# A change to a kernel

A Trainium2 kernel in raw Bass. Each change is traced through the code before it is run; then its result is given, and at the end why.

## The inputs

From the reference program:

~~~python
kernel_name = 'mk_conv_preact_d4_conv_nchw512_r2_dc5b54'
~~~

The reference program's inputs, by name, type and shape:

~~~text
x: float32 [32, 256, 28, 28]
L0_conv_gate_w: float32 [8, 256]
L0_conv_gate_b: float32 [8]
L0_conv_expert_w: float32 [8, 256, 256]
L1_conv_dw_w: float32 [256, 1, 3, 3]
L1_conv_dw_b: float32 [256]
L1_conv_bn1_g: float32 [256]
L1_conv_bn1_b: float32 [256]
L1_conv_bn1_m: float32 [256]
L1_conv_bn1_v: float32 [256]
L1_conv_pw_w: float32 [256, 256, 1, 1]
L1_conv_pw_b: float32 [256]
L1_conv_bn2_g: float32 [256]
L1_conv_bn2_b: float32 [256]
L1_conv_bn2_m: float32 [256]
L1_conv_bn2_v: float32 [256]
L2_conv_Wqkv: float32 [256, 768]
L2_conv_bqkv: float32 [768]
L2_conv_Wln: float32 [256, 256]
L2_conv_bln: float32 [256]
~~~

## The kernel

This version passes the check below. Parts that the changes do not touch are left out, as marked.

~~~python
from contextlib import ExitStack
import concourse.bass as bass
from concourse import mybir
ALU = mybir.AluOpType
ACT = mybir.ActivationFunctionType
F32 = mybir.dt.float32
F32R = mybir.dt.float32r
BF16 = mybir.dt.bfloat16
AX = mybir.AxisListType
P = 128
IMAGES = 32
C = 256
J = C // P
H = W = 28
HW = H * W
HALF = HW // 2
EXPERTS = 8
GROUP = C // 32
TAPS = 9
PH, PW = H + 2, W + 2
TOK = 112
M = HW // TOK
BOX_STEPS = 4
MIX_SLOTS = 4
UNROLL = 2
STAGES = 7
PARAMS = ["dw_b", "pw_b", "b_ln", "b_v", "bn1_g", "bn1_b", "bn1_m", "bn1_v", "bn2_g", "bn2_b", "bn2_m", "bn2_v"]
GN_EPS = 1e-5
BN_EPS = 1e-5
DW_THRESH = 4.0
PW_THRESH = 0.001
DIV_EPS = 1e-7
NORM_EPS = 1e-12
GN_SQ, GN_VAR, GN_R, GN_DONE = 1, 2, 3, 4
class Image:
    def __init__(self, pair, offset):
        self.pair, self.offset = pair, offset
    def __sub__(self, n):
        return Image(self.pair, self.offset - n)
    def __add__(self, n):
        return Image(self.pair, self.offset + n)
# ... lines 42 to 46 left out
    def odd(self):
        return self.offset % 2
    @property
    def active(self):
        return self.pair is not None or 0 <= self.offset < IMAGES
    @property
    def first(self):
        return self.pair is None and self.offset == 0
    @property
    def started(self):
        return self.pair is not None or self.offset >= 0
class Count:
    def __init__(self, sem, per=1):
        self.sem, self.per = sem, per
    def at(self, image, count=None):
        return image.times(self.per, self.per if count is None else count)
class DmaCount:
    def __init__(self, sems):
        self.sems = sems
    def of(self, image):
        return self.sems[image.odd]
    def at(self, image):
        turn = 16 * (image.offset // 2 + 1)
        return turn if image.pair is None else image.pair * 16 + turn
def build(nc, x, gate_wT, gate_b, expert_wT, dw_w, channel_params, pw_wT, w_qk, b_qk, w_vT, w_ln, group_mean, ident, out):
    with ExitStack() as ctx:
        def sb(name, shape, dt=F32):
            return ctx.enter_context(nc.sbuf_tensor(name, shape, dt))
        def sem(name):
            return ctx.enter_context(nc.semaphore(name))
        def sig(name, per=1):
            return Count(sem(name), per)
# ... lines 79 to 90 left out
        ones = sb("ones", [P, P])
# ... lines 92 to 108 left out
        x2 = sb("x2", [P, 2, J, HW])
        xn2 = sb("xn2", [P, J, HW])
        xn2_parts = sb("xn2_parts", [P, 2, J, HW], F32R)
        q2 = sb("q2", [TOK, M, C])
        k2 = sb("k2", [TOK, M, C])
        junk = sb("junk", [P, M * C], BF16)
        ksq = sb("ksq", [TOK, 2, C])
        ksum = sb("ksum", [TOK, 2, C])
        xT = sb("xT", [TOK, M, C])
        kx_parts = sb("kx_parts", [P, 2, J, C], F32R)
        attn_parts = sb("attn_parts", [P, 2, J, C], F32R)
        qT_parts = sb("qT_parts", [P, 2, J, HW], F32R)
        x3 = sb("x3", [P, 2, J, HW])
        x3pad = sb("x3pad", [P, J, PH, PW])
# ... lines 123 to 144 left out
        hmax = sb("hmax", [P, J])
        hmask = sb("hmask", [P, J])
        ymax = sb("ymax", [P, J])
        ymask = sb("ymask", [P, J])
        qk_sum = sb("qk_sum", [TOK, 2, M])
        qk_rec = sb("qk_rec", [TOK, 2, M])
        q_nsq = sb("q_nsq", [TOK, M])
        q_norm = sb("q_norm", [TOK, M])
        q_alpha = sb("q_alpha", [TOK, 3, M])
        k_norm = sb("k_norm", [P, J])
        k_inv = sb("k_inv", [P, 2, J])
        k_row = sb("k_row", [1, C])
        conv_ps = ctx.enter_context(nc.psum_tensor("conv_ps", [P, 4, 512], F32))
        tile_ps = ctx.enter_context(nc.psum_tensor("tile_ps", [P, 3, 512], F32))
        small_ps = ctx.enter_context(nc.psum_tensor("small_ps", [P, 512], F32))
        held = {name: sem(f"held_{name}") for name in ("dve", "pool", "sp")}
        def hold(eng, name):
            eng.sem_inc(held[name], 1)
        gate_loaded = sem("gate_loaded")
# ... lines 164 to 194 left out
        xn2_ready = sig("xn2_ready", J)
        xn2_hi = sig("xn2_hi", J)
        xn2_lo = sig("xn2_lo", J)
        qk_mm = sig("qk_mm", M)
        q2_ready = sig("q2_ready", M)
        k2_ready = sig("k2_ready", M)
        rec_step = sig("rec_step", 2)
        kn_ready = sig("kn_ready", M)
        q4_ready = sig("q4_ready", M)
        q_root = sig("q_root")
        alpha_step = sig("alpha_step", 3)
        qa_ready = sig("qa_ready", M)
        ksum_step = sig("ksum_step", 3 * M - 2)
        xT_mm = sig("xT_mm", 4)
        xT_ready = sig("xT_ready", 4)
        kx_mm = sig("kx_mm")
        kx_hi = sig("kx_hi")
        kx_lo = sig("kx_lo")
        ksum_mm = sig("ksum_mm")
        ksum_read = sig("ksum_read", 2)
        kinv_step = sig("kinv_step", 2)
        attn_w_mm = sig("attn_w_mm")
        attn_hi = sig("attn_hi", J)
        attn_lo = sig("attn_lo", J)
        qT_mm = sig("qT_mm", 4)
        qT_hi = sig("qT_hi", 4)
        qT_lo = sig("qT_lo", 4)
# ... lines 222 to 228 left out
        out_dram = out.rearrange("b (j p) h w -> b p j (h w)", p=P)
        def half(j):
            return slice(j * P, (j + 1) * P)
        def split(tile):
            return tile.rearrange("p (a n) -> p a n", a=2)
# ... lines 234 to 240 left out
        def conv_banks(j):
            return conv_ps[:, 2 * j:2 * j + 2, 0:HALF]
        def run(eng, step):
            first, last = 8, IMAGES - 2
            for t in range(-1, first):
                step(Image(None, t))
            with eng.Fori(first // UNROLL, last // UNROLL) as pair:
                for u in range(UNROLL):
                    step(Image(pair, u))
            for t in range(last, IMAGES + STAGES - 2):
                step(Image(None, t))
        PAIRS = [[2 * b, 2 * b + 1] if 2 * b + 1 < M else [2 * b] for b in range(4)]
        QUADS = [(j, ms) for j in range(J) for ms in ([0, 1, 2, 3], [4, 5, 6])]
        TAP_TURNS = [(0, 0)] + [turn for n in range(1, TAPS) for turn in ((0, n), (1, n - 1))] + [(1, TAPS - 1)]
# ... lines 255 to 270 left out
        GATE_LOADED, LOADED, EXPERTS_LOADED = 16 * len(gate_loads), 16 * len(loads), 16 * EXPERTS
        @block.sync
        def _(sp):
# ... lines 274 to 281 left out
            def step(t):
                Z, F = t + 1, t - 5
                if Z.active and (Z.pair is not None or Z.offset > 0):
                    if (Z - 2).active:
                        sp.wait_ge(x1_ready.sem, x1_ready.at(Z - 2))
                        hold(sp, "sp")
                    sp.dma_start(x0[:, Z.odd], x_dram[Z.times(1)]).then_inc(x_loaded.of(Z), 16)
                if F.active:
                    sp.wait_ge(x4_ready.sem, x4_ready.at(F))
                    sp.dma_start(out_dram[F.times(1)], x3[:, F.odd]).then_inc(stored.of(F), 16)
# ... lines 292 to 295 left out
        def _(pe):
            def setup():
                pe.wait_ge(w_loaded, LOADED)
                for i in range(J):
                    for d in range(J):
                        mm = nc.tensor.matmul(tile_ps[:, 0, i * C:(i + 1) * C], wvT_sb[:, d, half(i)],
                                              wln_sb[:, d, :], start=(d == 0), stop=(d == J - 1))
                mm.then_inc(setup_pe, 1)
                for o in range(J):
                    for d in range(J):
                        mm = nc.tensor.matmul(tile_ps[:, 1, o:o + 1], wln_sb[:, d, half(o)], bv_col[:, d:d + 1],
                                              start=(d == 0), stop=(d == J - 1))
                for d in range(J):
                    mm = nc.tensor.matmul(tile_ps[0:1, 2, 0:C], bv_col[:, d:d + 1], wln_sb[:, d, :],
                                          start=(d == 0), stop=(d == J - 1))
                mm.then_inc(setup_pe, 1)
            def setup_done():
                pe.wait_ge(setup_dve, SETUP_DVE)
                pe.wait_ge(bias_moved, 48)
            pe.wait_ge(gate_loaded, GATE_LOADED)
            pe.wait_ge(setup_pool, SETUP_POOL)
            def wait_free(*readers):
                for img, count, k in readers:
                    if img.active:
                        pe.wait_ge(count.sem, count.at(img, k))
                        return
            def group_means(Z, A, C_, E):
                if A.active:
                    pe.wait_ge(gate_step.sem, gate_step.at(A, 4))
                elif A.started:
                    pe.wait_ge(gn_read.sem, gn_read.at(A))
                if Z.active:
                    pe.wait_ge(gn_sums[0].sem, gn_sums[0].at(Z))
                for img, layer, made in ((A, 1, x1_ready), (C_, 2, x2_ready), (E, 3, x3_ready)):
                    if img.active:
                        pe.wait_ge(made.sem, made.at(img))
                        pe.wait_ge(gn_sums[layer].sem, gn_sums[layer].at(img))
                nc.tensor.matmul(small_ps[:, 0:16], gmean[:], gn_in[:].rearrange("p l n -> p (l n)"), start=True,
                                 stop=True).then_inc(gn_mm.sem, 1)
            def gate_logits(A):
                pe.wait_ge(gn_read.sem, gn_read.at(A))
                pe.wait_ge(gate_step.sem, gate_step.at(A, 3))
                for j in range(J):
                    mm = nc.tensor.matmul(small_ps[:, 0:EXPERTS], ones[:], gate_in[:, j, :], start=(j == 0),
                                          stop=(j == J - 1))
                mm.then_inc(gate_mm.sem, 1)
            def conv_tile(j, parts, first=True, last=True):
                for i, (wt, act) in enumerate(parts):
                    for a in range(2):
                        mm = nc.tensor.matmul(conv_ps[:, 2 * j + a, 0:HALF], wt[:, half(j)],
                                              act[:, a * HALF:(a + 1) * HALF],
                                              start=(first and i == 0), stop=(last and i == len(parts) - 1),
                                              skip_group_check=True)
                return mm
            def by_parts(wt, act):
                return [(wt[:, u, i, :], act[:, v, i, :]) for i in range(J) for u, v in ((0, 0), (0, 1), (1, 0))]
            def q_to_channels(E, banks):
                pe.wait_ge(qa_ready.sem, qa_ready.at(E))
                before = [[], [], [(E, kx_lo, 1)], [(E, qT_lo, 1)]]
                for n in banks:
                    j, ms = QUADS[n]
                    wait_free(*before[n])
                    for s, m in enumerate(ms):
                        mm = nc.tensor.transpose(tile_ps[:, QT_BANK[n], s * TOK:(s + 1) * TOK], q2[:, m, half(j)],
                                                 idn[0:TOK, 0:TOK])
                    mm.then_inc(qT_mm.sem, 1)
            def to_tokens(b, bank, source):
                for s, m in enumerate(PAIRS[b]):
                    for i in range(J):
                        mm = nc.tensor.transpose(tile_ps[0:TOK, bank, s * C + i * P:s * C + (i + 1) * P],
                                                 source[:, i, m * TOK:(m + 1) * TOK], idn[:])
                return mm
            def key_sums(E):
                wait_free((E, qT_lo, 2))
                pe.wait_ge(ksum_step.sem, ksum_step.at(E))
                bank = tile_ps[:, KSUM_BANK, :]
                nc.tensor.matmul(bank[0:1, 0:C], ones[0:TOK, 0:1], ksum[:, 0, :], start=True, stop=True)
                for c in range(J):
                    mm = nc.tensor.matmul(bank[:, C + c:C + c + 1], ksum[:, 1, half(c)], ones[0:TOK, 0:1],
                                          start=True, stop=True)
                mm.then_inc(ksum_mm.sem, 1)
            def attention_weights(E):
                wait_free((E, qT_lo, 3))
                pe.wait_ge(kx_lo.sem, kx_lo.at(E))
                pe.wait_ge(ksum_read.sem, ksum_read.at(E))
                for c in range(J):
                    dst = tile_ps[:, ATTN_BANK, c * C:(c + 1) * C]
                    nc.tensor.matmul(dst, k_row[:, half(c)], bv_ln[:], start=True, stop=False)
                    for i in range(J):
                        for u, v in ((0, 0), (0, 1), (1, 0)):
                            mm = nc.tensor.matmul(dst, kx_parts[:, u, i, half(c)], w_out[:, v, i, :], start=False,
                                                  stop=(i == J - 1 and u == 1))
                mm.then_inc(attn_w_mm.sem, 1)
            def value_out(B, D, E, F, j):
                wait_free((B, x1_ready, j + 1), (D, y_ready, j + 1), (F, x3_ready, j + 1))
                conv_tile(j, by_parts(w_out, xn2_parts), last=False).then_inc(value_mm.sem, 1)
            def attention_out(E, j):
                pe.wait_ge(attn_lo.sem, attn_lo.at(E))
                pe.wait_ge(qT_lo.sem, qT_lo.at(E))
                conv_tile(j, by_parts(attn_parts, qT_parts), first=False).then_inc(attn_mm.sem, 1)
            def pointwise(C_):
                pe.wait_ge(h_ready.sem, h_ready.at(C_))
                pe.wait_ge(pw_masked_ready.sem, pw_masked_ready.at(C_))
                for j in range(J):
                    wait_free((C_ - 2, x3_ready, j + 1), (C_ + 1, x1_ready, j + 1))
                    conv_tile(j, [(pw_masked[:, i, :], h[:, C_.odd, i, :]) for i in range(J)]).then_inc(pw_mm.sem, 1)
            def queries_keys(D):
                pe.wait_ge(xn2_lo.sem, xn2_lo.at(D))
                before = [[(D - 1, attn_lo, J)], [(D, xT_ready, 3)], [(D, xT_ready, 4)]
                          ] + [[(D, k2_ready, m - 2)] for m in range(3, M)]
                for m in range(M):
                    wait_free(*before[m])
                    bank = tile_ps[0:TOK, QK_BANK[m], :]
                    nc.tensor.matmul(bank, ones3[:], bqk3[:], start=True, stop=False)
                    for i in range(J):
                        for u, v in ((0, 0), (0, 1), (1, 0)):
                            mm = nc.tensor.matmul(bank, xn2_parts[:, u, i, m * TOK:(m + 1) * TOK], wqk[:, v, i, :],
                                                  start=False, stop=(i == J - 1 and u == 1))
                    mm.then_inc(qk_mm.sem, 1)
            def x2_to_tokens(D, E, banks):
                pe.wait_ge(xn2_ready.sem, xn2_ready.at(D))
                before = [[(E, qT_lo, 4)], [(E, ksum_read, 2)], [(D, xT_ready, 1)], [(D, xT_ready, 2)]]
                for b in banks:
                    wait_free(*before[b])
                    to_tokens(b, XT_BANK[b], xn2).then_inc(xT_mm.sem, 1)
            def mixed_conv(A):
                pe.wait_ge(xn0_ready.sem, xn0_ready.at(A))
                pe.wait_ge(mix_step.sem, mix_step.at(A))
                for j in range(J):
                    wait_free((A - 2, y_ready, j + 1), (A - 1, x1_ready, j + 1))
                    conv_tile(j, [(mixed[:, i * C:(i + 1) * C], xn0[:, i, :]) for i in range(J)]
                              ).then_inc(conv0_mm.sem, 1)
            def keys_x(D):
                pe.wait_ge(kn_ready.sem, kn_ready.at(D))
                pe.wait_ge(xT_ready.sem, xT_ready.at(D))
                for i in range(J):
                    for m in range(M):
                        mm = nc.tensor.matmul(tile_ps[:, KX_BANK, i * C:(i + 1) * C], xT[:, m, half(i)], k2[:, m, :],
                                              start=(m == 0), stop=(m == M - 1))
                mm.then_inc(kx_mm.sem, 1)
            def step(t):
                Z, A, B, C_, D, E, F = (t + 1 - n for n in range(STAGES))
                if E.active:
                    for j in range(J):
                        value_out(B, D, E, F, j)
                    q_to_channels(E, range(3))
                if A.active:
                    gate_logits(A)
                if t.first:
                    setup()
                if E.active:
                    q_to_channels(E, range(3, 4))
                    key_sums(E)
                if D.active:
                    x2_to_tokens(D, E, range(1))
                if E.active:
                    attention_weights(E)
                if D.active:
                    x2_to_tokens(D, E, range(1, 3))
                if E.active:
                    attention_out(E, 0)
                if D.active:
                    x2_to_tokens(D, E, range(3, 4))
                if E.active:
                    attention_out(E, 1)
                if D.active:
                    queries_keys(D)
                if C_.active:
                    pointwise(C_)
                if A.active:
                    mixed_conv(A)
                if t.first:
                    setup_done()
                if D.active:
                    keys_x(D)
                if t.pair is not None or t.offset < IMAGES + STAGES - 3:
                    group_means(Z, A, C_, E)
            run(pe, step)
        @block.vector
        def _(dve):
            setup = [0]
            def did(ins):
# ... lines 478 to 622 left out
            def box_sums(F, steps):
                for n in steps:
# ... lines 625 to 629 left out
                    dst, a, b = box_operands(0, n)
                    nc.vector.tensor_tensor(dst, a, b, ALU.add).then_inc(box_step[0].sem, 1)
            def make_x4(F):
                for j in range(J):
                    dve.wait_ge(box_step[j].sem, box_step[j].at(F))
                    x4 = x3[:, F.odd, j, :].rearrange("p (h w) -> p h w", w=W)
                    nc.vector.scalar_tensor_tensor(x4, x3pad[:, j, 1:1 + H, 1:1 + W], 1.0 / TAPS, x4, ALU.mult,
                                                   ALU.add).then_inc(x4_ready.sem, 1)
            def q_low(E):
                for n, (j, ms) in enumerate(QUADS):
                    cols = slice(ms[0] * TOK, (ms[-1] + 1) * TOK)
                    dve.wait_ge(qT_hi.sem, qT_hi.at(E, n + 1))
                    nc.vector.tensor_tensor(qT_parts[:, 1, j, cols], tile_ps[:, QT_BANK[n], 0:len(ms) * TOK],
                                            qT_parts[:, 0, j, cols].bitcast(F32), ALU.subtract).then_inc(qT_lo.sem, 1)
            def key_norms(E):
                dve.wait_ge(ksum_read.sem, ksum_read.at(E))
                nc.vector.tensor_scalar(k_inv[:, 0, :], k_norm[:], NORM_EPS, None, ALU.max).then_inc(kinv_step.sem, 1)
                dve.wait_ge(kinv_step.sem, kinv_step.at(E, 1))
                nc.vector.reciprocal(k_inv[:, 1, :], k_inv[:, 0, :]).then_inc(kinv_step.sem, 1)
            def attention_weights_low(E):
                dve.wait_ge(attn_hi.sem, attn_hi.at(E))
                for c in range(J):
                    nc.vector.scalar_tensor_tensor(attn_parts[:, 1, c, :], tile_ps[:, ATTN_BANK, c * C:(c + 1) * C],
                                                   k_inv[:, 1, c:c + 1], attn_parts[:, 0, c, :].bitcast(F32),
                                                   ALU.mult, ALU.subtract).then_inc(attn_lo.sem, 1)
            def x2_low(D):
                for j in range(J):
                    dve.wait_ge(xn2_hi.sem, xn2_hi.at(D, j + 1))
                    nc.vector.tensor_tensor(xn2_parts[:, 1, j, :], xn2[:, j, :], xn2_parts[:, 0, j, :].bitcast(F32),
                                            ALU.subtract).then_inc(xn2_lo.sem, 1)
            def reciprocal_sums(D):
                dve.wait_ge(k2_ready.sem, k2_ready.at(D))
                nc.vector.tensor_scalar(qk_rec[:], qk_sum[:], DIV_EPS, None, ALU.add).then_inc(rec_step.sem, 1)
                dve.wait_ge(rec_step.sem, rec_step.at(D, 1))
                nc.vector.reciprocal(qk_rec[:], qk_rec[:]).then_inc(rec_step.sem, 1)
            def q_scales(D):
                dve.wait_ge(q_root.sem, q_root.at(D))
                nc.vector.tensor_scalar(q_alpha[:, 0, :], q_norm[:], NORM_EPS, None, ALU.max).then_inc(alpha_step.sem, 1)
                dve.wait_ge(alpha_step.sem, alpha_step.at(D, 1))
                nc.vector.reciprocal(q_alpha[:, 1, :], q_alpha[:, 0, :]).then_inc(alpha_step.sem, 1)
                dve.wait_ge(alpha_step.sem, alpha_step.at(D, 2))
                nc.vector.scalar_tensor_tensor(q_alpha[:, 2, :], q_alpha[:, 1, :], float(HW) ** -0.5, qk_rec[:, 0, :],
                                               ALU.mult, ALU.mult).then_inc(alpha_step.sem, 1)
            def kx_low(E):
                dve.wait_ge(kx_hi.sem, kx_hi.at(E))
                nc.vector.tensor_tensor(kx_parts[:, 1], tile_ps[:, KX_BANK, :].rearrange("p (i c) -> p i c", i=J),
                                        kx_parts[:, 0].bitcast(F32), ALU.subtract).then_inc(kx_lo.sem, 1)
            def step(t):
                Z, A, B, C_, D, E, F = (t + 1 - n for n in range(STAGES))
# ... lines 679 to 732 left out
        def _(act):
            def setup():
                act.wait_ge(setup_dve, SETUP_BN)
                nc.scalar.activation(bn_shift[:], bn_tmp[:], ACT.Sqrt).then_inc(setup_act, 1)
                for k in range(3):
                    act.dma_start(bqk3[k:k + 1, :], bqk_parts[:, k, :]).then_inc(bias_moved, 16)
            act.wait_ge(setup_pool, SETUP_POOL)
            def junk_free(*writers):
                for img, count in writers:
                    if img.active:
                        act.wait_ge(count.sem, count.at(img))
                        return
            def deviations(A):
                act.wait_ge(gn.sem, gn.at(A, GN_VAR))
                nc.scalar.activation(gn_sd[:], gn_var[:], ACT.Sqrt).then_inc(gn_sqrt.sem, 1)
            def sum_squares(layer, img, source, ready):
                for j in range(J):
                    act.wait_ge(ready.sem, ready.at(img, j + 1))
                    nc.scalar.activation(junk[:, j * HW:(j + 1) * HW], source[:, j, :], ACT.Square,
                                         accum_out=gn_in[:, layer, 2 + j:3 + j]).then_inc(gn_sums[layer].sem, 1)
# ... lines 753 to 757 left out
            def normalise_x2(A, D):
                if (D - 1).active:
                    act.wait_ge(xT_mm.sem, xT_mm.at(D - 1))
                    act.wait_ge(xn2_lo.sem, xn2_lo.at(D - 1))
                normalise(A, 2, [xn2[:, j, :] for j in range(J)], [x2[:, D.odd, j, :] for j in range(J)], xn2_ready)
            def normalise_x3(A, F):
                if (F - 1).active:
                    act.wait_ge(x4_ready.sem, x4_ready.at(F - 1))
                normalise(A, 3, [x3pad[:, j, 1:1 + H, 1:1 + W] for j in range(J)],
                          [x3[:, F.odd, j, :].rearrange("p (h w) -> p h w", w=W) for j in range(J)], x3pad_ready)
            def normalise_x0(A, B):
                if B.active:
                    act.wait_ge(conv0_mm.sem, conv0_mm.at(B))
                normalise(A, 0, [xn0[:, j, :] for j in range(J)], [x0[:, A.odd, j, :] for j in range(J)], xn0_ready)
            def gated_experts(A):
# ... lines 773 to 776 left out
                for k in range(1 + MIX_SLOTS):
                    nc.scalar.activation(mixed[:] if k == 0 else mix_tmp[:, k - 1, :],
                                         expert_sb[:, k, :], ACT.Identity,
                                         scale=gate[:, k:k + 1]).then_inc(mix_mul.sem, 1)
            def x0_sum(Z, n):
                func, first = ((ACT.Square, 2), (ACT.Identity, 0))[n // J]
# ... lines 783 to 791 left out
            def q_high(E):
                if (E - 1).active:
                    act.wait_ge(attn_mm.sem, attn_mm.at(E - 1))
                for n, (j, ms) in enumerate(QUADS):
                    act.wait_ge(qT_mm.sem, qT_mm.at(E, n + 1))
                    nc.scalar.copy(qT_parts[:, 0, j, ms[0] * TOK:(ms[-1] + 1) * TOK],
                                   tile_ps[:, QT_BANK[n], 0:len(ms) * TOK]).then_inc(qT_hi.sem, 1)
            def copy_tokens(D, banks):
                if (D - 1).active:
                    act.wait_ge(kx_mm.sem, kx_mm.at(D - 1))
                for b in banks:
                    ms = PAIRS[b]
                    act.wait_ge(xT_mm.sem, xT_mm.at(D, b + 1))
                    nc.scalar.copy(xT[:, ms[0]:ms[-1] + 1, :],
                                   tile_ps[0:TOK, XT_BANK[b], 0:len(ms) * C].rearrange("p (m c) -> p m c", c=C)
                                   ).then_inc(xT_ready.sem, 1)
            def key_sums(E):
                act.wait_ge(ksum_mm.sem, ksum_mm.at(E))
                nc.scalar.copy(k_row[:], tile_ps[0:1, KSUM_BANK, 0:C]).then_inc(ksum_read.sem, 1)
                nc.scalar.activation(k_norm[:], tile_ps[:, KSUM_BANK, C:C + J], ACT.Sqrt).then_inc(ksum_read.sem, 1)
            def attention_weights_high(E):
                act.wait_ge(attn_w_mm.sem, attn_w_mm.at(E))
                act.wait_ge(kinv_step.sem, kinv_step.at(E))
                for c in range(J):
                    nc.scalar.activation(attn_parts[:, 0, c, :], tile_ps[:, ATTN_BANK, c * C:(c + 1) * C],
                                         ACT.Identity, scale=k_inv[:, 1, c:c + 1]).then_inc(attn_hi.sem, 1)
            def x2_high(D):
                act.wait_ge(xn2_ready.sem, xn2_ready.at(D))
                if (D - 1).active:
                    act.wait_ge(value_mm.sem, value_mm.at(D - 1))
                for j in range(J):
                    nc.scalar.copy(xn2_parts[:, 0, j, :], xn2[:, j, :]).then_inc(xn2_hi.sem, 1)
            def relu_h(B, j):
                act.wait_ge(dw_step[j].sem, dw_step[j].at(B))
                nc.scalar.activation(h[:, B.odd, j, :], h[:, B.odd, j, :], ACT.Relu, bias=bn_shift[:, 0, j:j + 1],
                                     scale=bn_scale[:, 0, j:j + 1]).then_inc(h_ready.sem, 1)
            def relu_y(C_, j):
                if (C_ - 2).active:
                    act.wait_ge(x3_ready.sem, x3_ready.at(C_ - 2))
                act.wait_ge(pw_mm.sem, pw_mm.at(C_, j + 1))
                nc.scalar.activation(split(x2[:, C_.odd, j, :]), conv_banks(j), ACT.Relu,
                                     bias=bn_shift[:, 1, j:j + 1],
                                     scale=bn_scale[:, 1, j:j + 1]).then_inc(y_ready.sem, 1)
            def square_qk(D, m):
                if m == 0 and (D - 1).active:
                    act.wait_ge(qT_mm.sem, qT_mm.at(D - 1))
                    act.wait_ge(kx_mm.sem, kx_mm.at(D - 1))
                    act.wait_ge(ksum_step.sem, ksum_step.at(D - 1))
                act.wait_ge(qk_mm.sem, qk_mm.at(D, m + 1))
                bank = tile_ps[0:TOK, QK_BANK[m], :]
                nc.scalar.activation(q2[:, m, :], bank[:, 0:C], ACT.Square,
                                     accum_out=qk_sum[:, 0, m:m + 1]).then_inc(q2_ready.sem, 1)
                nc.scalar.activation(k2[:, m, :], bank[:, C:2 * C], ACT.Square,
                                     accum_out=qk_sum[:, 1, m:m + 1]).then_inc(k2_ready.sem, 1)
            def q_norms(D):
                act.wait_ge(rec_step.sem, rec_step.at(D))
                for m in range(M):
                    nc.scalar.activation(junk[0:TOK, m * C:(m + 1) * C], q2[:, m, :], ACT.Square,
                                         scale=qk_rec[:, 0, m:m + 1],
                                         accum_out=q_nsq[:, m:m + 1]).then_inc(q4_ready.sem, 1)
                act.wait_ge(q4_ready.sem, q4_ready.at(D))
                nc.scalar.activation(q_norm[:], q_nsq[:], ACT.Sqrt).then_inc(q_root.sem, 1)
            def scale_q(D):
                act.wait_ge(alpha_step.sem, alpha_step.at(D))
                for m in range(M):
                    nc.scalar.activation(q2[:, m, :], q2[:, m, :], ACT.Identity,
                                         scale=q_alpha[:, 2, m:m + 1]).then_inc(qa_ready.sem, 1)
            def kx_high(E):
                act.wait_ge(kx_mm.sem, kx_mm.at(E))
                if (E - 1).active:
                    act.wait_ge(attn_w_mm.sem, attn_w_mm.at(E - 1))
                nc.scalar.copy(kx_parts[:, 0], tile_ps[:, KX_BANK, :].rearrange("p (i c) -> p i c", i=J)
                               ).then_inc(kx_hi.sem, 1)
            def step(t):
                Z, A, B, C_, D, E, F = (t + 1 - n for n in range(STAGES))
                if A.started:
                    deviations(A)
                if E.active:
                    kx_high(E)
                if D.active:
                    normalise_x2(A, D)
                if E.active:
                    q_high(E)
                    key_sums(E)
                if D.active:
                    copy_tokens(D, range(1))
                if F.active:
                    normalise_x3(A, F)
                if E.active:
                    attention_weights_high(E)
                if D.active:
                    copy_tokens(D, range(1, 3))
                    x2_high(D)
                if C_.active:
                    relu_h(C_, 1)
                if D.active:
                    copy_tokens(D, range(3, 4))
                if A.active:
                    normalise_x0(A, B)
                if A.active:
                    gated_experts(A)
                if t.first:
                    setup()
                for m in range(M):
                    if D.active:
                        square_qk(D, m)
                    if Z.active and 0 < m <= 2 * J:
                        x0_sum(Z, m - 1)
                if E.active:
                    junk_free((Z, gn_sums[0]))
                    sum_squares(3, E, x3[:, E.odd], x3_ready)
                if C_.active:
                    relu_y(C_, 0)
                if C_.active:
                    relu_y(C_, 1)
                if D.active:
                    junk_free((E, gn_sums[3]), (Z, gn_sums[0]))
                    q_norms(D)
                if C_.active:
                    junk_free((D, q4_ready), (E, gn_sums[3]), (Z, gn_sums[0]))
                    sum_squares(2, C_, x2[:, C_.odd], x2_ready)
                if t.first:
                    act.wait_ge(setup_dve, SETUP_DVE)
                if A.active:
                    junk_free((C_, gn_sums[2]), (Z, gn_sums[0]))
                    sum_squares(1, A, x1[:, A.odd], x1_ready)
                if D.active:
                    scale_q(D)
                if B.active:
                    relu_h(B, 0)
            run(act, step)
        @block.gpsimd
        def _(pool):
            nc.gpsimd.memset(ones[:], 1.0).then_inc(setup_pool, 1)
            nc.gpsimd.memset(ones3[:], 1.0).then_inc(setup_pool, 1)
            nc.gpsimd.memset(xpad[:], 0.0).then_inc(setup_pool, 1)
            nc.gpsimd.memset(x3pad[:], 0.0).then_inc(setup_pool, 1)
            nc.gpsimd.memset(row_sums[:], 0.0).then_inc(setup_pool, 1)
            nc.gpsimd.memset(gn_in[:], 0.0).then_inc(setup_pool, 1)
            def normalise_x1(A, B, C_):
                pool.wait_ge(setup_pool, SETUP_POOL)
                pool.wait_ge(gn.sem, gn.at(A))
                if C_.active:
                    for count in dw_step:
                        pool.wait_ge(count.sem, count.at(C_))
                hold(pool, "pool")
                for j in range(J):
                    nc.gpsimd.tensor_scalar(xpad[:, j, 1:1 + H, 1:1 + W],
                                            x1[:, B.odd, j, :].rearrange("p (h w) -> p h w", w=W),
                                            gn_r[:, 1, j:j + 1], gn_s[:, 1, j:j + 1], ALU.mult,
                                            ALU.add).then_inc(xpad_ready.sem, 1)
            def box_sums(F):
                pool.wait_ge(x3pad_ready.sem, x3pad_ready.at(F))
                for n in range(BOX_STEPS):
                    if n:
                        pool.wait_ge(box_step[1].sem, box_step[1].at(F, n))
                    nc.gpsimd.tensor_tensor(*box_operands(1, n), ALU.add).then_inc(box_step[1].sem, 1)
            def mask_weights(C_):
                if (C_ - 1).active:
                    pool.wait_ge(pw_mm.sem, pw_mm.at(C_ - 1))
                pool.wait_ge(w_loaded, LOADED)
                pool.wait_ge(hmask_step.sem, hmask_step.at(C_))
                hold(pool, "pool")
                for j in range(J):
                    nc.gpsimd.tensor_scalar(pw_masked[:, j, :], pw_sb[:, j, :], hmask[:, j:j + 1], 0.0, ALU.mult,
                                            ALU.add).then_inc(pw_masked_ready.sem, 1)
            def mix(A):
                for k in range(1, EXPERTS):
                    slot = mix_tmp[:, (k - 1) % MIX_SLOTS, :]
                    rest = k - MIX_SLOTS
                    if rest > 0:
                        pool.wait_ge(mix_step.sem, mix_step.at(A, rest))
                        hold(pool, "pool")
                        nc.gpsimd.tensor_scalar(slot, expert_sb[:, k, :], gate[:, k:k + 1], 0.0, ALU.mult,
                                                ALU.add).then_inc(mix_mul_rest.sem, 1)
                        pool.wait_ge(mix_mul_rest.sem, mix_mul_rest.at(A, rest))
                    else:
                        pool.wait_ge(mix_mul.sem, mix_mul.at(A, k + 1))
                    if k > 1:
                        pool.wait_ge(mix_step.sem, mix_step.at(A, k - 1))
                    nc.gpsimd.tensor_tensor(mixed[:], mixed[:], slot, ALU.add).then_inc(mix_step.sem, 1)
            def scale_k(D):
                pool.wait_ge(rec_step.sem, rec_step.at(D))
                hold(pool, "pool")
                for m in range(M):
                    nc.gpsimd.tensor_scalar(k2[:, m, :], k2[:, m, :], qk_rec[:, 1, m:m + 1], 0.0, ALU.mult,
                                            ALU.add).then_inc(kn_ready.sem, 1)
            def sum_k(D):
                if (D - 1).active:
                    pool.wait_ge(ksum_mm.sem, ksum_mm.at(D - 1))
                done = 0
                for m in range(M):
                    pool.wait_ge(kn_ready.sem, kn_ready.at(D, m + 1))
                    if m == 0:
                        nc.gpsimd.tensor_tensor(ksum[:, 1, :], k2[:, 0, :], k2[:, 0, :], ALU.mult).then_inc(
                            ksum_step.sem, 1)
                        done += 1
                        continue
                    if m >= 3:
                        pool.wait_ge(ksum_step.sem, ksum_step.at(D, 3 * (m - 2) + 1))
                    nc.gpsimd.tensor_tensor(ksq[:, m % 2, :], k2[:, m, :], k2[:, m, :], ALU.mult).then_inc(
                        ksum_step.sem, 1)
                    a = k2[:, 0, :] if m == 1 else ksum[:, 0, :]
                    nc.gpsimd.tensor_tensor(ksum[:, 0, :], a, k2[:, m, :], ALU.add).then_inc(ksum_step.sem, 1)
                    done += 2
                    pool.wait_ge(ksum_step.sem, ksum_step.at(D, done))
                    nc.gpsimd.tensor_tensor(ksum[:, 1, :], ksum[:, 1, :], ksq[:, m % 2, :], ALU.add).then_inc(
                        ksum_step.sem, 1)
                    done += 1
            def step(t):
                Z, A, B, C_, D, E, F = (t + 1 - n for n in range(STAGES))
                if B.active:
                    normalise_x1(A, B, C_)
                if F.active:
                    box_sums(F)
                if C_.active:
                    mask_weights(C_)
                if A.active:
                    mix(A)
                if D.active:
                    scale_k(D)
                    sum_k(D)
            run(pool, step)
SETUP_PARTS = 12 + 6 + 5
SETUP_BN = SETUP_PARTS + 2
SETUP_DVE = SETUP_BN + 10 + 2 + 2 + 2
SETUP_POOL = 6
QT_BANK, KSUM_BANK, ATTN_BANK = [0, 1, 2, 0], 1, 2
XT_BANK, QK_BANK, KX_BANK = [0, 1, 0, 1], [(m + 2) % 3 for m in range(M)], 2
def kernel(x, L0_conv_gate_w, L0_conv_gate_b, L0_conv_expert_w, L1_conv_dw_w, L1_conv_dw_b, L1_conv_bn1_g,
           L1_conv_bn1_b, L1_conv_bn1_m, L1_conv_bn1_v, L1_conv_pw_w, L1_conv_pw_b, L1_conv_bn2_g, L1_conv_bn2_b,
           L1_conv_bn2_m, L1_conv_bn2_v, L2_conv_Wqkv, L2_conv_bqkv, L2_conv_Wln, L2_conv_bln):
    import numpy as np
    import concourse.bacc as bacc
    from concourse.bass_utils import run_bass_kernel_spmd
    c = np.arange(P)
    group_mean = ((c[:, None] // GROUP) == (c[None, :] // GROUP)).astype(np.float32) / (GROUP * HW)
    per_channel = {
        "dw_b": L1_conv_dw_b, "pw_b": L1_conv_pw_b, "b_ln": L2_conv_bln, "b_v": np.asarray(L2_conv_bqkv)[2 * C:],
        "bn1_g": L1_conv_bn1_g, "bn1_b": L1_conv_bn1_b, "bn1_m": L1_conv_bn1_m, "bn1_v": L1_conv_bn1_v,
        "bn2_g": L1_conv_bn2_g, "bn2_b": L1_conv_bn2_b, "bn2_m": L1_conv_bn2_m, "bn2_v": L1_conv_bn2_v,
    }
    arrays = {
        "x": x,
        "gate_wT": np.asarray(L0_conv_gate_w).T,
        "gate_b": L0_conv_gate_b,
        "expert_wT": np.asarray(L0_conv_expert_w).transpose(0, 2, 1),
        "dw_w": L1_conv_dw_w,
        "channel_params": np.stack([np.asarray(per_channel[name]).reshape(J, P) for name in PARAMS]).transpose(2, 0, 1),
        "pw_wT": np.asarray(L1_conv_pw_w)[:, :, 0, 0].T,
        "w_qk": np.asarray(L2_conv_Wqkv)[:, :2 * C],
        "b_qk": np.asarray(L2_conv_bqkv)[:2 * C],
        "w_vT": np.asarray(L2_conv_Wqkv)[:, 2 * C:].T,
        "w_ln": L2_conv_Wln,
        "group_mean": group_mean,
        "ident": np.eye(P, dtype=np.float32),
    }
    arrays = {name: np.ascontiguousarray(a) for name, a in arrays.items()}
    nc = bacc.Bacc("TRN2", target_bir_lowering=False, num_devices=1)
    t = {name: nc.dram_tensor(name, a.shape, mybir.dt.from_np(a.dtype), kind="ExternalInput").ap()
         for name, a in arrays.items()}
    out = nc.dram_tensor("out", (IMAGES, C, H, W), F32, kind="ExternalOutput").ap()
    build(nc, out=out, **t)
    r = run_bass_kernel_spmd(nc, [arrays], core_ids=[0])
    return r.results[0]["out"]
~~~

## The check

Each version is built for the chip and then run in the instruction-level simulator with its race detector on. The run must end, and the outputs must be finite and agree with the reference within bounds. A version can fail by a data race, a semaphore race, a deadlock, NaN or inf, wrong values, a read of memory that it has not written, or a refusal by the build. The simulator fills memory that was never written with NaN and refuses most reads of bytes that still belong to an earlier tile.

## Change 1, to the kernel above

~~~diff
--- before.py
+++ after.py
@@ -112,8 +112,7 @@
         q2 = sb("q2", [TOK, M, C])
         k2 = sb("k2", [TOK, M, C])
         junk = sb("junk", [P, M * C], BF16)
-        ksq = sb("ksq", [TOK, 2, C])
-        ksum = sb("ksum", [TOK, 2, C])
+        k4 = sb("k4", [TOK, M, C])
         xT = sb("xT", [TOK, M, C])
         kx_parts = sb("kx_parts", [P, 2, J, C], F32R)
         attn_parts = sb("attn_parts", [P, 2, J, C], F32R)
@@ -148,6 +147,8 @@
         ymask = sb("ymask", [P, J])
         qk_sum = sb("qk_sum", [TOK, 2, M])
         qk_rec = sb("qk_rec", [TOK, 2, M])
+        qk_sums = sb("qk_sums", [TOK, 2, M])
+        k_rec2 = sb("k_rec2", [TOK, M])
         q_nsq = sb("q_nsq", [TOK, M])
         q_norm = sb("q_norm", [TOK, M])
         q_alpha = sb("q_alpha", [TOK, 3, M])
@@ -198,15 +199,14 @@
         qk_mm = sig("qk_mm", M)
         q2_ready = sig("q2_ready", M)
         k2_ready = sig("k2_ready", M)
-        rec_step = sig("rec_step", 2)
-        kn_ready = sig("kn_ready", M)
+        rec_step = sig("rec_step", 3)
+        k4_ready = sig("k4_ready")
         q4_ready = sig("q4_ready", M)
         q_root = sig("q_root")
         alpha_step = sig("alpha_step", 3)
         qa_ready = sig("qa_ready", M)
-        ksum_step = sig("ksum_step", 3 * M - 2)
         xT_mm = sig("xT_mm", 4)
-        xT_ready = sig("xT_ready", 4)
+        xT_ready = sig("xT_ready", M)
         kx_mm = sig("kx_mm")
         kx_hi = sig("kx_hi")
         kx_lo = sig("kx_lo")
@@ -351,7 +351,7 @@
                 return [(wt[:, u, i, :], act[:, v, i, :]) for i in range(J) for u, v in ((0, 0), (0, 1), (1, 0))]
             def q_to_channels(E, banks):
                 pe.wait_ge(qa_ready.sem, qa_ready.at(E))
-                before = [[], [], [(E, kx_lo, 1)], [(E, qT_lo, 1)]]
+                before = [[], [(E, ksum_read, 2)], [(E, kx_lo, 1)], [(E, qT_lo, 1)]]
                 for n in banks:
                     j, ms = QUADS[n]
                     wait_free(*before[n])
@@ -365,14 +365,18 @@
                         mm = nc.tensor.transpose(tile_ps[0:TOK, bank, s * C + i * P:s * C + (i + 1) * P],
                                                  source[:, i, m * TOK:(m + 1) * TOK], idn[:])
                 return mm
-            def key_sums(E):
-                wait_free((E, qT_lo, 2))
-                pe.wait_ge(ksum_step.sem, ksum_step.at(E))
+            def key_sums(D):
+                wait_free((D, xT_ready, 4))
+                pe.wait_ge(k4_ready.sem, k4_ready.at(D))
+                pe.wait_ge(rec_step.sem, rec_step.at(D))
                 bank = tile_ps[:, KSUM_BANK, :]
-                nc.tensor.matmul(bank[0:1, 0:C], ones[0:TOK, 0:1], ksum[:, 0, :], start=True, stop=True)
+                for m in range(M):
+                    nc.tensor.matmul(bank[0:1, 0:C], qk_rec[:, 1, m:m + 1], k2[:, m, :], start=(m == 0),
+                                     stop=(m == M - 1), skip_group_check=True)
                 for c in range(J):
-                    mm = nc.tensor.matmul(bank[:, C + c:C + c + 1], ksum[:, 1, half(c)], ones[0:TOK, 0:1],
-                                          start=True, stop=True)
+                    for m in range(M):
+                        mm = nc.tensor.matmul(bank[:, C + c:C + c + 1], k4[:, m, half(c)], k_rec2[:, m:m + 1],
+                                              start=(m == 0), stop=(m == M - 1), skip_group_check=True)
                 mm.then_inc(ksum_mm.sem, 1)
             def attention_weights(E):
                 wait_free((E, qT_lo, 3))
@@ -401,7 +405,7 @@
                     conv_tile(j, [(pw_masked[:, i, :], h[:, C_.odd, i, :]) for i in range(J)]).then_inc(pw_mm.sem, 1)
             def queries_keys(D):
                 pe.wait_ge(xn2_lo.sem, xn2_lo.at(D))
-                before = [[(D - 1, attn_lo, J)], [(D, xT_ready, 3)], [(D, xT_ready, 4)]
+                before = [[(D - 1, attn_lo, J)], [(D - 1, qT_lo, 4)], [(D - 1, qT_lo, 2)]
                           ] + [[(D, k2_ready, m - 2)] for m in range(3, M)]
                 for m in range(M):
                     wait_free(*before[m])
@@ -412,9 +416,9 @@
                             mm = nc.tensor.matmul(bank, xn2_parts[:, u, i, m * TOK:(m + 1) * TOK], wqk[:, v, i, :],
                                                   start=False, stop=(i == J - 1 and u == 1))
                     mm.then_inc(qk_mm.sem, 1)
-            def x2_to_tokens(D, E, banks):
+            def x2_to_tokens(D, banks):
                 pe.wait_ge(xn2_ready.sem, xn2_ready.at(D))
-                before = [[(E, qT_lo, 4)], [(E, ksum_read, 2)], [(D, xT_ready, 1)], [(D, xT_ready, 2)]]
+                before = [[(D, k2_ready, 5)], [(D, k2_ready, 6)], [(D, k2_ready, 7)], [(D, xT_ready, 2)]]
                 for b in banks:
                     wait_free(*before[b])
                     to_tokens(b, XT_BANK[b], xn2).then_inc(xT_mm.sem, 1)
@@ -426,10 +430,11 @@
                     conv_tile(j, [(mixed[:, i * C:(i + 1) * C], xn0[:, i, :]) for i in range(J)]
                               ).then_inc(conv0_mm.sem, 1)
             def keys_x(D):
-                pe.wait_ge(kn_ready.sem, kn_ready.at(D))
-                pe.wait_ge(xT_ready.sem, xT_ready.at(D))
+                pe.wait_ge(k2_ready.sem, k2_ready.at(D))
                 for i in range(J):
                     for m in range(M):
+                        if i == 0 and m in (0, M - 1):
+                            pe.wait_ge(xT_ready.sem, xT_ready.at(D, M if m else M - 1))
                         mm = nc.tensor.matmul(tile_ps[:, KX_BANK, i * C:(i + 1) * C], xT[:, m, half(i)], k2[:, m, :],
                                               start=(m == 0), stop=(m == M - 1))
                 mm.then_inc(kx_mm.sem, 1)
@@ -445,29 +450,24 @@
                     setup()
                 if E.active:
                     q_to_channels(E, range(3, 4))
-                    key_sums(E)
-                if D.active:
-                    x2_to_tokens(D, E, range(1))
-                if E.active:
                     attention_weights(E)
-                if D.active:
-                    x2_to_tokens(D, E, range(1, 3))
                 if E.active:
                     attention_out(E, 0)
-                if D.active:
-                    x2_to_tokens(D, E, range(3, 4))
-                if E.active:
                     attention_out(E, 1)
                 if D.active:
                     queries_keys(D)
                 if C_.active:
                     pointwise(C_)
+                if D.active:
+                    x2_to_tokens(D, range(3))
                 if A.active:
                     mixed_conv(A)
                 if t.first:
                     setup_done()
                 if D.active:
+                    x2_to_tokens(D, range(3, 4))
                     keys_x(D)
+                    key_sums(D)
                 if t.pair is not None or t.offset < IMAGES + STAGES - 3:
                     group_means(Z, A, C_, E)
             run(pe, step)
@@ -659,9 +659,13 @@
                                             ALU.subtract).then_inc(xn2_lo.sem, 1)
             def reciprocal_sums(D):
                 dve.wait_ge(k2_ready.sem, k2_ready.at(D))
-                nc.vector.tensor_scalar(qk_rec[:], qk_sum[:], DIV_EPS, None, ALU.add).then_inc(rec_step.sem, 1)
+                nc.vector.tensor_scalar(qk_sums[:], qk_sum[:], DIV_EPS, None, ALU.add).then_inc(rec_step.sem, 1)
                 dve.wait_ge(rec_step.sem, rec_step.at(D, 1))
-                nc.vector.reciprocal(qk_rec[:], qk_rec[:]).then_inc(rec_step.sem, 1)
+                if (D - 1).active:
+                    dve.wait_ge(ksum_mm.sem, ksum_mm.at(D - 1))
+                nc.vector.reciprocal(qk_rec[:], qk_sums[:]).then_inc(rec_step.sem, 1)
+                dve.wait_ge(rec_step.sem, rec_step.at(D, 2))
+                nc.vector.tensor_tensor(k_rec2[:], qk_rec[:, 1, :], qk_rec[:, 1, :], ALU.mult).then_inc(rec_step.sem, 1)
             def q_scales(D):
                 dve.wait_ge(q_root.sem, q_root.at(D))
                 nc.vector.tensor_scalar(q_alpha[:, 0, :], q_norm[:], NORM_EPS, None, ALU.max).then_inc(alpha_step.sem, 1)
@@ -796,15 +800,17 @@
                     act.wait_ge(qT_mm.sem, qT_mm.at(E, n + 1))
                     nc.scalar.copy(qT_parts[:, 0, j, ms[0] * TOK:(ms[-1] + 1) * TOK],
                                    tile_ps[:, QT_BANK[n], 0:len(ms) * TOK]).then_inc(qT_hi.sem, 1)
-            def copy_tokens(D, banks):
+            def copy_tokens(D, tiles):
                 if (D - 1).active:
                     act.wait_ge(kx_mm.sem, kx_mm.at(D - 1))
-                for b in banks:
-                    ms = PAIRS[b]
-                    act.wait_ge(xT_mm.sem, xT_mm.at(D, b + 1))
-                    nc.scalar.copy(xT[:, ms[0]:ms[-1] + 1, :],
-                                   tile_ps[0:TOK, XT_BANK[b], 0:len(ms) * C].rearrange("p (m c) -> p m c", c=C)
-                                   ).then_inc(xT_ready.sem, 1)
+                act.wait_ge(rec_step.sem, rec_step.at(D, 2))
+                for m in tiles:
+                    act.wait_ge(xT_mm.sem, xT_mm.at(D, m // 2 + 1))
+                    nc.scalar.activation(xT[:, m, :], tile_ps[0:TOK, XT_BANK[m // 2], m % 2 * C:(m % 2 + 1) * C], ACT.Identity,
+                                         scale=qk_rec[:, 1, m:m + 1]).then_inc(xT_ready.sem, 1)
+            def fourth_powers(D):
+                act.wait_ge(k2_ready.sem, k2_ready.at(D))
+                nc.scalar.activation(k4[:], k2[:], ACT.Square).then_inc(k4_ready.sem, 1)
             def key_sums(E):
                 act.wait_ge(ksum_mm.sem, ksum_mm.at(E))
                 nc.scalar.copy(k_row[:], tile_ps[0:1, KSUM_BANK, 0:C]).then_inc(ksum_read.sem, 1)
@@ -836,7 +842,7 @@
                 if m == 0 and (D - 1).active:
                     act.wait_ge(qT_mm.sem, qT_mm.at(D - 1))
                     act.wait_ge(kx_mm.sem, kx_mm.at(D - 1))
-                    act.wait_ge(ksum_step.sem, ksum_step.at(D - 1))
+                    act.wait_ge(ksum_mm.sem, ksum_mm.at(D - 1))
                 act.wait_ge(qk_mm.sem, qk_mm.at(D, m + 1))
                 bank = tile_ps[0:TOK, QK_BANK[m], :]
                 nc.scalar.activation(q2[:, m, :], bank[:, 0:C], ACT.Square,
@@ -867,25 +873,20 @@
                 if A.started:
                     deviations(A)
                 if E.active:
+                    key_sums(E)
                     kx_high(E)
                 if D.active:
                     normalise_x2(A, D)
                 if E.active:
                     q_high(E)
-                    key_sums(E)
-                if D.active:
-                    copy_tokens(D, range(1))
                 if F.active:
                     normalise_x3(A, F)
                 if E.active:
                     attention_weights_high(E)
                 if D.active:
-                    copy_tokens(D, range(1, 3))
                     x2_high(D)
                 if C_.active:
                     relu_h(C_, 1)
-                if D.active:
-                    copy_tokens(D, range(3, 4))
                 if A.active:
                     normalise_x0(A, B)
                 if A.active:
@@ -900,10 +901,14 @@
                 if E.active:
                     junk_free((Z, gn_sums[0]))
                     sum_squares(3, E, x3[:, E.odd], x3_ready)
+                if D.active:
+                    fourth_powers(D)
                 if C_.active:
                     relu_y(C_, 0)
                 if C_.active:
                     relu_y(C_, 1)
+                if D.active:
+                    copy_tokens(D, range(M))
                 if D.active:
                     junk_free((E, gn_sums[3]), (Z, gn_sums[0]))
                     q_norms(D)
@@ -970,34 +975,6 @@
                     if k > 1:
                         pool.wait_ge(mix_step.sem, mix_step.at(A, k - 1))
                     nc.gpsimd.tensor_tensor(mixed[:], mixed[:], slot, ALU.add).then_inc(mix_step.sem, 1)
-            def scale_k(D):
-                pool.wait_ge(rec_step.sem, rec_step.at(D))
-                hold(pool, "pool")
-                for m in range(M):
-                    nc.gpsimd.tensor_scalar(k2[:, m, :], k2[:, m, :], qk_rec[:, 1, m:m + 1], 0.0, ALU.mult,
-                                            ALU.add).then_inc(kn_ready.sem, 1)
-            def sum_k(D):
-                if (D - 1).active:
-                    pool.wait_ge(ksum_mm.sem, ksum_mm.at(D - 1))
-                done = 0
-                for m in range(M):
-                    pool.wait_ge(kn_ready.sem, kn_ready.at(D, m + 1))
-                    if m == 0:
-                        nc.gpsimd.tensor_tensor(ksum[:, 1, :], k2[:, 0, :], k2[:, 0, :], ALU.mult).then_inc(
-                            ksum_step.sem, 1)
-                        done += 1
-                        continue
-                    if m >= 3:
-                        pool.wait_ge(ksum_step.sem, ksum_step.at(D, 3 * (m - 2) + 1))
-                    nc.gpsimd.tensor_tensor(ksq[:, m % 2, :], k2[:, m, :], k2[:, m, :], ALU.mult).then_inc(
-                        ksum_step.sem, 1)
-                    a = k2[:, 0, :] if m == 1 else ksum[:, 0, :]
-                    nc.gpsimd.tensor_tensor(ksum[:, 0, :], a, k2[:, m, :], ALU.add).then_inc(ksum_step.sem, 1)
-                    done += 2
-                    pool.wait_ge(ksum_step.sem, ksum_step.at(D, done))
-                    nc.gpsimd.tensor_tensor(ksum[:, 1, :], ksum[:, 1, :], ksq[:, m % 2, :], ALU.add).then_inc(
-                        ksum_step.sem, 1)
-                    done += 1
             def step(t):
                 Z, A, B, C_, D, E, F = (t + 1 - n for n in range(STAGES))
                 if B.active:
@@ -1008,16 +985,13 @@
                     mask_weights(C_)
                 if A.active:
                     mix(A)
-                if D.active:
-                    scale_k(D)
-                    sum_k(D)
             run(pool, step)
 SETUP_PARTS = 12 + 6 + 5
 SETUP_BN = SETUP_PARTS + 2
 SETUP_DVE = SETUP_BN + 10 + 2 + 2 + 2
 SETUP_POOL = 6
 QT_BANK, KSUM_BANK, ATTN_BANK = [0, 1, 2, 0], 1, 2
-XT_BANK, QK_BANK, KX_BANK = [0, 1, 0, 1], [(m + 2) % 3 for m in range(M)], 2
+XT_BANK, QK_BANK, KX_BANK = [0, 1, 2, 0], [(m + 2) % 3 for m in range(M)], 2
 def kernel(x, L0_conv_gate_w, L0_conv_gate_b, L0_conv_expert_w, L1_conv_dw_w, L1_conv_dw_b, L1_conv_bn1_g,
            L1_conv_bn1_b, L1_conv_bn1_m, L1_conv_bn1_v, L1_conv_pw_w, L1_conv_pw_b, L1_conv_bn2_g, L1_conv_bn2_b,
            L1_conv_bn2_m, L1_conv_bn2_v, L2_conv_Wqkv, L2_conv_bqkv, L2_conv_Wln, L2_conv_bln):
~~~

### Trace

1. Hunks in order.
- SBUF: `ksq` and `ksum` go, `k4` [112,7,256] arrives, and so do `qk_sums` [112,2,7] and `k_rec2` [112,7].
- Semaphores: `rec_step` goes from 2 to 3 per image and `xT_ready` from 4 to 7. `k4_ready` is added; `kn_ready` and `ksum_step` go.
- PE: `q_to_channels` gains `ksum_read` for bank 1. `key_sums` takes D and accumulates over 7 tiles into bank 1. New `before` lists appear in `queries_keys` and `x2_to_tokens`, `keys_x` waits differently, and the step is reordered.
- DVE: `reciprocal_sums` has three steps and waits on `ksum_mm` of D-1.
- ACT: `copy_tokens` goes per tile with a scale, `fourth_powers` is new, `key_sums` moves to the front, and the copies move after `relu_y`.
- Pool: `scale_k` and `sum_k` go.
- `XT_BANK` becomes [0,1,2,0].

2. Arithmetic. The old code used kn = k2·r, with ksum0 = Σkn, ksum1 = Σkn², and kx = Σ xTᵀ·kn. The new `xT` tile is scaled by `qk_rec[:, 1, m:m + 1]`, one value per token partition, and multiplied with unscaled `k2`: the same product. The row sum uses lhsT `qk_rec[:, 1, m:m+1]` [112,1] and rhs `k2[:, m, :]`, giving [1,256]. The squares use `k4[:, m, half(c)]` [112,128] and `k_rec2[:, m:m+1]`, giving Σk2²r² in [128,1]. `k_rec2` is qk_rec[:,1] squared. The values agree, and all operands are F32 on 112 partitions.

3. Do the three groups in bank 1 clear each other's partial sums? The Trainium skill's PSUM page says a first matmul clears written-bits over the whole bank for the quadrants it touches, without clearing data. The row group runs m=0..6 to its end, then c=0 runs 7 matmuls, then c=1. No group is open when another starts, so finished data remains. `skip_group_check=True` only covers the group check. `keys_x` likewise finishes i=0 before i=1.

4. Bank reuse within one image. QK_BANK is 2,0,1,2,0,1,2.
- XT b=0, bank 0: the last QK user is m=4, and the wait is `k2_ready, 5`.
- b=1, bank 1: m=5, wait 6.
- b=2, bank 2: m=6, wait 7.
- b=3, bank 0: tiles 0 and 1 are read by the first two copies, wait `xT_ready, 2`.
- `keys_x`, bank 2: tiles 4 and 5 must be read. The loop at i=0, m=0 waits `xT_ready` 6, and at m=6 it waits 7, covering tile 6. For i=1 all seven are already there.
- `key_sums`, bank 1: tiles 2 and 3, wait 4.
`k2_ready` follows the q2 read on ACT's FIFO, so each count covers both halves of its bank.

5. Bank reuse into the next step. `q_to_channels` n=0 writes bank 0 with an empty list. Its last reader is tile 6's copy, and PE already waited for `xT_ready` 7 in `keys_x`. n=1, bank 1: `(E, ksum_read, 2)` covers both ACT reads. n=2, bank 2: `kx_lo` follows `kx_hi`. n=3: `qT_lo` 1. Attention weights in bank 2 wait `qT_lo` 3. Then QK m=0 (bank 2) waits `attn_lo`, m=1 (bank 0) waits `qT_lo` 4, m=2 (bank 1) waits `qT_lo` 2, and m=3 waits `k2_ready` 1. For the first image D=0 at t=3 the D-1 lists are empty, but the setup banks were released by `setup_done()` at t=0.

6. Is `k4` overwritten while PE reads it? `fourth_powers(D)` follows `square_qk(D,0)` on ACT, which waits `ksum_mm.at(D - 1)`. The first write precedes the first read through `k4_ready`. The same wait and `kx_mm` protect `k2`. `xT` is guarded by `kx_mm` at D-1.

7. `qk_rec` has new PE and ACT readers. DVE waits `ksum_mm` of D-1 before the reciprocal. PE reached that increment only after `xT_ready` 7 of D-1, so the ACT copies are finished too. The q half was read by `q_norms(D-1)`; ACT issued it before the square_qk(D) instructions, and `q_scales(D-1)` waited on `q_root`, which follows `q4_ready` at its full count. `k_rec2` is written after the same `ksum_mm` wait. Its RAW on `qk_rec` waits `rec_step` 2, and the one on `qk_sums` waits 1.

8. `qk_sum` is rewritten by `square_qk(D+1)`. ACT waited `rec_step.at(D, 2)` and later `rec_step.at(D)`, now 3, so the DVE read is done. PE waits the full 3 before reading `k_rec2`. Only DVE increments `rec_step`, and only ACT increments `xT_ready`.

9. Moving ACT `key_sums(E)` ahead of `q_high(E)` drops the earlier `attn_mm(E-1)` wait before `k_row` is rewritten. Can `attention_weights(E-1)` still be reading it? `ksum_mm(E)` was issued on PE in the previous step, after `attention_weights(E-1)`, and matmuls complete in program order. ACT also waited `attn_w_mm` at E-1. For `k_norm`, ACT waited `kinv_step.at(E-1)`. `k_inv` is rewritten only after `ksum_read(E)`, which ACT issues after its E-1 scaling; the DVE reader's `attn_lo` at E-1 was waited for by PE in `attention_out`, before PE's `ksum_mm(E)`, which ACT waits for ahead of `ksum_read(E)`. All ordered.

10. `xn2` now stays in use until late in the step. The next `normalise_x2` waits `xT_mm.at(D - 1)` with 4 per image. `to_tokens` still increments four times, once for each b.

11. Deadlock, middle step. PE: `queries_keys(D)`, `pointwise(C_)`, x2 b=0..2, `mixed_conv(A)`, b=3, `keys_x`, `key_sums`. ACT reaches `copy_tokens` after `square_qk`, `sum_squares(3)`, `fourth_powers` and `relu_y`. Those need qk_mm, attn_mm through x3, and pw_mm, all issued before b=0. b=2 needs `k2_ready` 7, which needs qk_mm 7 and `x0_sum`, whose load waits an earlier x1. `mixed_conv` needs y_ready, which ACT gives before the copies. b=3 needs two copies, those need rec_step 2, and DVE needs k2_ready and last step's ksum_mm. `q_norms` already waited rec_step right beside that place. DVE's own step order is left out; its printed new wait on `ksum_mm` refers only to an earlier step. No printed cycle exists.

12. Start of the next step: `deviations(A)` needs group means, which PE issues after `key_sums`. ACT `key_sums(E)` then needs a past increment, and PE n=1 waits on it without ACT needing n=1 first. At the tail, image 31 is D at t=34 and E at t=35, both inside the run.

13. Pool's removed `hold(pool, "pool")` increments `held`. No printed line waits on it, and the hidden lines are not judged. Pool's remaining steps do not read `k2`. No printed user of `kn_ready` or `ksum_step` remains.

14. Legality. `ACT.Square` works on matching [112,7,256] shapes. `copy_tokens` reads tile 6 at columns 0:256 of bank 0, exactly where b=3 wrote. SBUF growth is 7168+56+28-4096 = 3156 bytes per partition; the full total cannot be formed.

15. No fault follows from the traced lines. The riskiest new access is the rewrite of `qk_rec` while PE's `key_sums` of the previous image may use it; `dve.wait_ge(ksum_mm.sem, ksum_mm.at(D - 1))` closes it. What remains is the hidden DVE order and the space total. The forecast is a pass.

Verdict before the run: it passes the check (chance of passing: 87 in 100).

### Result

The version passed the check.

## Why change 1 passed

A near version failed with a data race:

~~~text
RaceCondition: Single-core race (core 0)
READ(k_rec2) without proper synchronization with prior op WRITE(k_rec2) which is DVE instruction #182, but this READ is only synchronized with DVE instructions through #181.
Prior Instruction I-3605 : DVE TensorTensor wait:S[rec_step]>=2 out=[dt.float32@k_rec2_set:[[7, 112], [1, 7]]] in=[dt.float32@qk_rec_set+7:[[14, 112], [1, 7]], dt.float32@qk_rec_set+7:[[14, 112], [1, 7]]] op=AluOpType.mult  update:S[rec_step]++1
[cut]
~~~

From that version to this one:

~~~diff
--- before.py
+++ after.py
@@ -369,4 +369,5 @@
                 wait_free((D, xT_ready, 4))
                 pe.wait_ge(k4_ready.sem, k4_ready.at(D))
+                pe.wait_ge(rec_step.sem, rec_step.at(D))
                 bank = tile_ps[:, KSUM_BANK, :]
                 for m in range(M):
@@ -376,5 +377,5 @@
                     for m in range(M):
                         mm = nc.tensor.matmul(bank[:, C + c:C + c + 1], k4[:, m, half(c)], k_rec2[:, m:m + 1],
-                                              start=False, stop=(m == M - 1), skip_group_check=True)
+                                              start=(m == 0), stop=(m == M - 1), skip_group_check=True)
                 mm.then_inc(ksum_mm.sem, 1)
             def attention_weights(E):
~~~

The tightest place is the new PE read of `k_rec2`. DVE writes it as the third step of `reciprocal_sums`, after `dve.wait_ge(rec_step.sem, rec_step.at(D, 2))`. PE's `key_sums` reads it as the moving operand against `k4`. The line that orders the two is `pe.wait_ge(rec_step.sem, rec_step.at(D))`, which with `rec_step = sig("rec_step", 3)` asks for all three increments.

The near version lacks that line. It also has `start=False` on every matmul of the column groups; that flag decides whether old PSUM data is added in and orders nothing, so it does not bear on this message. Its other waits give less: `wait_free((D, xT_ready, 4))` leads through the ACT copies to `rec_step.at(D, 2)`, the reciprocal. `k4_ready` follows only `k2_ready` and ACT's square. That fits the message: the read is synchronized with DVE instructions through #181, while the write is #182, I-3605, whose own wait is `S[rec_step]>=2` and whose update is the next increment. The message does not print the reader, but the `k_rec2[:, m:m + 1]` matmul is the only read of `k_rec2` in the printed code.

The rule is from the message and the code: a read must be ordered after the completion of the write itself, and the second increment says nothing about the third. On a chip the near version could use an unfinished or previous image's `k_rec2`; not run.

The trace in hindsight. The forecast was right. Step 8 decided it: "PE waits the full 3 before reading `k_rec2`", with DVE as the only incrementer of `rec_step`. Step 15 ranked the rewrite of `qk_rec` as riskiest, while the near run broke on the read of `k_rec2`; both are closed by printed lines. Step 11 left DVE's step order open and step 14 the space total, since those lines are not printed; step 13 likewise left hidden users of `held`. The pass settles these for the build and the simulator. The growth recounts to 7168+56+28-4096 = 3156 bytes.

To carry over. When a derived value is added as one more step on a counted semaphore, check that each reader waits for that last step, and that a chain through another engine does not stop at an earlier count.
